# A change to a kernel

A Trainium2 kernel in raw Bass. Each change is traced through the code before it is run; then its result is given, and at the end why.

## The inputs

From the reference program:

~~~python
kernel_name = 'mk_prb_d1_jaxref_r8_1d46a1'
_drawn_inputs = setup_inputs
def setup_inputs(seed: int=0):
    np.random.seed(seed)
    _w = jnp.asarray
    def _L0_attn_setup():
        import jax, jax.numpy as jnp
        import numpy as np
        B, T, D = (2, 256, 256)
        QH, KVH = (16, 4)
        HD = D // QH
        def rotate_half(x):
            d = x.shape[-1] // 2
            return jnp.concatenate([-x[..., d:], x[..., :d]], axis=-1)
        def rope_tables(head_dim, seq_len, theta=10000.0):
            freqs = 1.0 / theta ** (jnp.arange(0, head_dim, 2, dtype=jnp.float32) / head_dim)
            t = jnp.arange(seq_len, dtype=jnp.float32)
            ang = t[:, None] * freqs[None, :]
            cos = jnp.tile(jnp.cos(ang), (1, 2))
            sin = jnp.tile(jnp.sin(ang), (1, 2))
            return (cos, sin)
        def apply_rope(x, cos, sin):
            c = cos[None, None, :, :]
            s = sin[None, None, :, :]
            return x * c + rotate_half(x) * s
        key = jax.random.key(seed)
        kx, kq, kk, kv, ko = jax.random.split(key, 5)
        scale = D ** (-0.5)
        return {'x': jax.random.normal(kx, (B, T, D), dtype=jnp.float32), 'wq': jax.random.normal(kq, (D, D), dtype=jnp.float32) * scale, 'wk': jax.random.normal(kk, (D, KVH * HD), dtype=jnp.float32) * scale, 'wv': jax.random.normal(kv, (D, KVH * HD), dtype=jnp.float32) * scale, 'wo': jax.random.normal(ko, (D, D), dtype=jnp.float32) * scale}
    _L0_attn_in = _L0_attn_setup()
    def _L0_ffn_setup():
        import jax, jax.numpy as jnp
        import numpy as np
        B, S, D, E, FF, TOPK = (4, 256, 256, 8, 64, 2)
        key = jax.random.key(seed)
        k0, k1, k2, k3, k4 = jax.random.split(key, 5)
        x = jax.random.normal(k0, (B, S, D), dtype=jnp.float32)
        router_w = jax.random.normal(k1, (E, D), dtype=jnp.float32) * 0.02
        w1 = jax.random.normal(k2, (E, D, FF), dtype=jnp.float32) * 0.02
        w2 = jax.random.normal(k3, (E, FF, D), dtype=jnp.float32) * 0.02
        w3 = jax.random.normal(k4, (E, D, FF), dtype=jnp.float32) * 0.02
        return {'x': x, 'router_w': router_w, 'w1': w1, 'w2': w2, 'w3': w3}
    _L0_ffn_in = _L0_ffn_setup()
    _d = {'L0_attn_x': _L0_attn_in['x'], 'L0_attn_wq': _L0_attn_in['wq'], 'L0_attn_wk': _L0_attn_in['wk'], 'L0_attn_wv': _L0_attn_in['wv'], 'L0_attn_wo': _L0_attn_in['wo'], 'L0_ffn_router_w': _L0_ffn_in['router_w'], 'L0_ffn_w1': _L0_ffn_in['w1'], 'L0_ffn_w2': _L0_ffn_in['w2'], 'L0_ffn_w3': _L0_ffn_in['w3']}
    _x0 = _d['L0_attn_x']
    _d['L0_attn_x'] = jax.random.normal(jax.random.fold_in(jax.random.key(seed), 1), (2, 1024, 256), dtype=_x0.dtype)
    del _x0
    return _d
def setup_inputs(seed=0):
    import zlib
    import numpy as np
    out = dict(_drawn_inputs(seed))
    spreads = {}
    factors = {'L0_ffn_router_w': 8.0,
     'L0_ffn_w1': 8.0,
     'L0_ffn_w2': 8.0,
     'L0_ffn_w3': 8.0,
     'L0_attn_wq': 2.777,
     'L0_attn_wk': 2.747}
    for name, (base, spread) in spreads.items():
        noise = np.random.default_rng([zlib.crc32(name.encode()), seed]).standard_normal(out[name].shape)
        drawn = base * np.exp(spread * noise) if base else spread * noise
        out[name] = jnp.asarray(drawn.astype(out[name].dtype))
    for name, factor in factors.items():
        out[name] = (out[name] * factor).astype(out[name].dtype)
    return out
~~~

## The kernel

This version passes the check below.

~~~python
from contextlib import ExitStack
import numpy as np
import concourse.bass as bass
from concourse import mybir
F32 = mybir.dt.float32
BF16 = mybir.dt.bfloat16
ALU = mybir.AluOpType
ACT = mybir.ActivationFunctionType
AX = mybir.AxisListType
P = 128
D = 256
KT = D // P
BATCH, SEQ = 2, 1024
TOKENS = BATCH * SEQ
TILES = TOKENS // P
LOADS = 4
HD = 16
QH, KVH = 16, 4
GRP = QH // KVH
QK_COLS = (QH + KVH) * HD
V_COL, R_COL = QK_COLS, QK_COLS + KVH * HD
E, FF = 8, 64
EF = E * FF
PROJ = R_COL + E
UNITS = BATCH * KVH
QT = SEQ // P
CHUNK = 512
CQ = CHUNK // P
CHUNKS = SEQ // CHUNK
TERMS = [(0, 0), (0, 1), (1, 0), (1, 1), (0, 2), (2, 0), (1, 2)]
SROWS = HD * len(TERMS)
CROWS = SROWS + 2
VW = 32
RING = 3
BANKS = 2
LN_EPS = 1e-5
BIG = 1e30
SLOTS = [(i, h, 2) for i in range(4) for h in (0, 2)] + [(i, h, 1) for i in range(4, QT) for h in range(GRP)]
HALF_END = [7, len(SLOTS) - 1]
GROUPS = [(c, kb) for c in range(CHUNKS) for n in range(CQ)
          for kb in (CQ * c + n, *range(c * n, c * (n + 1)))]
NS, NG = len(SLOTS), len(GROUPS)
STARTS = [min(n for n, g in enumerate(GROUPS) if g[0] == c) for c in range(CHUNKS)]
ENDS = [max(n for n, g in enumerate(GROUPS) if g[0] == c) for c in range(CHUNKS)]
def queries(c, kb):
    q0 = max(kb * P, c * CHUNK)
    return q0, (c + 1) * CHUNK - q0
def on_diagonal(g):
    return GROUPS[g][1] >= CQ * GROUPS[g][0]
SCORES = []
for _g, _group in enumerate(GROUPS):
    _n = queries(*_group)[1]
    _heads = CHUNK // _n if CHUNK % _n == 0 else 1
    SCORES += [(_g, j, _heads) for j in range(0, GRP, _heads)]
NT = len(SCORES)
TILES_TO = [sum(t[0] <= g for t in SCORES) for g in range(NG)]
MASKS = sum(on_diagonal(g) for g in range(NG))
MASKS_TO = [sum(on_diagonal(h) for h in range(g + 1)) for g in range(NG)]
FIRST = "mmmmmmmmmmtmmmmmmmmmmmmmm"
BODY = "smsmstsmsmssmsmspssmpssmsmspsmspkmtsmspsmsmsusspsmsmspssmmsspsmspsmsmspssmmppmku"
LAST = "ssgsssstssessegppsessespsspskesseussespssessepssespsecssepssepssespsepepku"
KINDS = dict(m="max", s="scores", p="product", k="take", u="untwist", t="turn", g="gates", e="experts", c="cast")
def plan(order):
    own = "s" in order
    steps = [("values",)] if own else []
    for at, kind in enumerate(order):
        n = order[:at].count(kind)
        steps.append((KINDS[kind], 1 - n if kind == "t" and own else n))
        if kind == "s" and n + 1 in TILES_TO and on_diagonal(SCORES[n][0]):
            steps.append(("mask", SCORES[n][0]))
        if kind == "m" and n in HALF_END:
            steps.append(("parts", HALF_END.index(n)))
    return steps
def build(nc, x, w_proj, wo, w1, w3, w2, cos, sin, out, parts):
    ctx = ExitStack()
    with ctx:
        def sb(name, shape, dt=F32):
            return ctx.enter_context(nc.sbuf_tensor(name, shape, dt))
        def sem(name):
            return ctx.enter_context(nc.semaphore(name))
        def views(flat, *shapes):
            got, at = [], 0
            for shape in shapes:
                n = int(np.prod(shape))
                names = "abc"[:len(shape)]
                got.append(flat[:, at:at + n].rearrange(f"p ({' '.join(names)}) -> p {' '.join(names)}",
                                                        **dict(zip(names, shape))))
                at += n
            return got
        ps = ctx.enter_context(nc.psum_tensor("ps", [P, 8, 512], F32))
        X = sb("X", [P, TILES, D])
        XNB = sb("XNB", [P, KT, TOKENS], BF16)
        WP = sb("WP", [P, KT, PROJ])
        WO = sb("WO", [P, KT, D])
        W1 = sb("W1", [P, KT, EF], BF16)
        W3 = sb("W3", [P, KT, EF], BF16)
        W2 = sb("W2", [P, EF // P, D], BF16)
        COS = sb("COS", [P, TILES, HD])
        SIN = sb("SIN", [P, TILES, HD])
        IDF = sb("IDF", [P, P])
        IDB = sb("IDB", [P, P], BF16)
        HIDE = sb("HIDE", [P, P], BF16)
        PART = sb("PART", [P, 3, 3, TOKENS], BF16)
        QS = sb("QS", [P, UNITS, GRP, SEQ], BF16)
        KS = sb("KS", [P, UNITS, SEQ], BF16)
        VA = sb("VA", [P, UNITS, QT, VW])
        RS = sb("RS", [P, TILES, E])
        GATE = sb("GATE", [P, TILES, E])
        STAT = sb("STAT", [P, TILES, 6])
        MV = sb("MV", [P, TILES, 2])
        VE = sb("VE", [P, TILES])
        RSTD = sb("RSTD", [P, TILES])
        NHALF = sb("NHALF", [P, TILES])
        EARLY = sb("EARLY", [P, RING * GRP * CHUNK])
        XN, XT, RC, RR, QK, R1 = views(EARLY[:], [2, D], [2, KT, P], *[[2, QK_COLS]] * 3, [2, 3 * P])
        PR, = views(EARLY[:], [RING, GRP, CHUNK])
        VS = sb("VS", [P, QT, VW])
        OA = sb("OA", [P, CHUNK])
        RCP = sb("RCP", [P, CQ, GRP])
        MX = sb("MX", [P, 2, CQ, GRP])
        MP = sb("MP", [P, 2, CQ, 2, GRP], BF16)
        MT = sb("MT", [2 * GRP, 2, CHUNK], BF16)
        AO, = views(PART[:].rearrange("p c a n -> p (c a n)").bitcast(F32), [UNITS, QT, GRP * HD])
        late = views(QS[:].rearrange("p u j n -> p (u j n)").bitcast(F32), *[[2, EF]] * 3, [TILES, EF // 2], [2, D], [2, KT, P])
        TH, HA, HG, HB, AC, AT = late
        HB = HB.rearrange("p t n -> p (t n)").bitcast(BF16).rearrange("p (t n) -> p t n", n=EF)
        HT, = views(EARLY[:].bitcast(BF16), [2, EF // P, P])
        RANK = sb("RANK", [P, E])
        G1, G2, HOT0, HOT1 = (sb(n, [P, TILES, E]) for n in ("G1", "G2", "HOT0", "HOT1"))
        TOP0, TOP1, FIRST_RANK, EX, P0, P1 = (sb(n, [P, TILES, 1]) for n in ("TOP0", "TOP1", "FIRST_RANK", "EX", "P0", "P1"))
        S1 = sb("S1", [P, KT, EF])
        S2 = S1[:].rearrange("p k (a n) -> p (k a) n", n=D)
        x_in = [sem(f"x_in{i}") for i in range(TILES // LOADS)]
        (w_in, wo_in, w1_in, w3_in, w2_in, tab_in) = map(
            sem, ("w_in", "wo_in", "w1_in", "w3_in", "w2_in", "tab_in"))
        (zeroed, made, ones, w_cast, passed) = map(sem, ("zeroed", "made", "ones", "w_cast", "passed"))
        (stat, mv, ve, rstd, xn, xt_ps, xt_sb, xb_sb, pj_ps, rot, v_taken, r_taken, qk, qt_ps, high, rest, mid, low) = map(
            sem, ("stat", "mv", "ve", "rstd", "xn", "xt_ps", "xt_sb", "xb_sb", "pj_ps", "rot", "v_taken", "r_taken", "qk",
                  "qt_ps", "high", "rest", "mid", "low"))
        (parts_out, stack_in, stacked) = map(sem, ("parts_out", "stack_in", "stacked"))
        (s_ps, s_max, m_high, m_parts, m_turned, m_taken, m_rows) = map(
            sem, ("s_ps", "s_max", "m_high", "m_parts", "m_turned", "m_taken", "m_rows"))
        (t_ps, probs, masked, v_set, pv, o_taken, o_turned, o_rcp, o_norm) = map(
            sem, ("t_ps", "probs", "masked", "v_set", "pv", "o_taken", "o_turned", "o_rcp", "o_norm"))
        (gstep, gdiff, gexp) = map(sem, ("gstep", "gdiff", "gexp"))
        (up_ps, tanhed, silu, gated, hidden, h_ps, h_sb, a_copied, a_ps, a_sb, out_ps, y_ready, y_out) = map(
            sem, ("up_ps", "tanhed", "silu", "gated", "hidden", "h_ps", "h_sb", "a_copied", "a_ps", "a_sb", "out_ps",
                  "y_ready", "y_out"))
        def after(eng, s, count):
            if not (isinstance(count, int) and count <= 0):
                eng.wait_ge(s, count)
        def wait_apart(eng, s, count):
            after(eng, s, count)
            if not isinstance(count, int):
                eng.sem_inc(passed, 1)
        def xt_bank(p):
            return ps[:, p, 0:D]
        def pj_bank(p):
            return ps[:, 2 + p, :]
        def qt_bank(p):
            return ps[:, 4 + p, 0:3 * P]
        def slot_banks(n):
            return ps[:, 2 * (n % 2):2 * (n % 2) + 2, :]
        def score_bank(n):
            return ps[:, 4 + n % BANKS, :]
        o_bank = ps[:, 6, :]
        turn_bank = ps[:, 7, :]
        turn_bf = ps[:, 7, :].bitcast(BF16)
        def a_bank(p):
            return ps[:, p, 0:D]
        def y_bank(p):
            return ps[:, 2 + p, 0:D]
        def h_bank(p):
            return ps[:, 4 + p, :].bitcast(BF16)[:, 0:EF]
        first_plan, body, last_plan = plan(FIRST), plan(BODY), plan(LAST)
        def over_lagged(eng, step, lead, lag, first):
            turns = (TILES - lead - first) // 2
            for t in range(-lead, first):
                step(t, t % 2)
            with eng.Fori(0, turns) as it:
                step(it * 2 + first, 0)
                step(it * 2 + first + 1, 1)
            for t in range(first + 2 * turns, TILES + lag):
                step(t, t % 2)
        def over_units(eng, step):
            step(first_plan, None, 0)
            with eng.Fori(0, UNITS - 1) as u:
                step(body, u, u + 1)
            step(last_plan, UNITS - 1, None)
        def has(t, lag):
            return not isinstance(t, int) or 0 <= t - lag < TILES
        block = ctx.enter_context(nc.Block())
        @block.sync
        def _(sp):
            for n in range(TILES // LOADS):
                tiles = slice(n * LOADS, (n + 1) * LOADS)
                sp.dma_start(X[:, tiles, :], x[n * LOADS * P:(n + 1) * LOADS * P, :].rearrange("(s p) d -> p s d", p=P)
                             ).then_inc(x_in[n], 16)
            sp.wait_ge(ones, 1)
            def store_parts(b):
                for c in range(CHUNKS):
                    n = b * CHUNKS + c
                    tokens = slice(n * CHUNK, (n + 1) * CHUNK)
                    sp.wait_ge(high, (n + 1) * CQ)
                    sp.wait_ge(mid, (n + 1) * CQ)
                    sp.wait_ge(low, (n + 1) * CQ)
                    sp.dma_start(parts[:, :, :, tokens].rearrange("c a p t -> p (c a) t"),
                                 PART[:, :, :, tokens].rearrange("p c a t -> p (c a) t")).then_inc(parts_out, 16)
            def load_stacks(b):
                sp.wait_ge(parts_out, (b + 1) * CHUNKS * 16)
                tokens = slice(b * SEQ, (b + 1) * SEQ)
                units = slice(b * KVH, (b + 1) * KVH)
                for n, (_, kp) in enumerate(TERMS):
                    sp.dma_start(KS[HD * n:HD * (n + 1), units, :],
                                 parts[kp, 2, 64:P, tokens].rearrange("(g d) t -> d g t", d=HD)).then_inc(stack_in, 16)
                for g0, g1 in ((0, 1), (1, KVH)):
                    for n, (qp, _) in enumerate(TERMS):
                        heads = parts[qp].rearrange("a (h d) t -> d (a h) t", d=HD)[:, GRP * g0:GRP * g1, tokens]
                        sp.dma_start(QS[HD * n:HD * (n + 1), b * KVH + g0:b * KVH + g1, :, :].rearrange("p u j t -> p (u j) t"),
                                     heads).then_inc(stack_in, 16)
                    sp.wait_ge(stack_in, 16 * len(TERMS) * (3 * b + 2 + g0))
                    sp.sem_inc(stacked, g1 - g0)
            store_parts(0)
            load_stacks(0)
            store_parts(1)
            def rows_of_maxima(v):
                for half in range(2):
                    wait_apart(sp, m_taken, v * 2 + half + 1)
                    for part in range(2):
                        dst = QS[SROWS + part:SROWS + part + 1, bass.ds(v, 1), :, half * CHUNK:(half + 1) * CHUNK]
                        sp.dma_start(dst.rearrange("p u j q -> p (u j) q"),
                                     MT[part * GRP:(part + 1) * GRP, half, :]).then_inc(m_rows, 16)
                    wait_apart(sp, m_rows, (v * 2 + half + 1) * 32)
            rows_of_maxima(0)
            load_stacks(1)
            with sp.Fori(1, UNITS) as v:
                rows_of_maxima(v)
            sp.wait_ge(w_cast, 2)
            sp.dma_start(S2, w2.rearrange("(k p) n -> p k n", p=P)).then_inc(w2_in, 16)
            with sp.Fori(0, TILES) as t:
                wait_apart(sp, y_ready, t + 1)
                sp.dma_start(out[bass.ds(t * P, P), :], X[:, bass.ds(t, 1), :].rearrange("p a d -> p (a d)")
                             ).then_inc(y_out, 16)
            sp.wait_ge(y_out, 16 * TILES)
        @block.gpsimd
        def _(pool):
            g = nc.gpsimd
            g.memset(IDF[:], 0.0).then_inc(zeroed, 1)
            g.memset(IDB[:], 0.0).then_inc(zeroed, 1)
            g.memset(HIDE[:], 0.0).then_inc(zeroed, 1)
            g.memset(NHALF[:], -0.5).then_inc(zeroed, 1)
            pool.wait_ge(zeroed, 4)
            for t in (IDF, IDB):
                g.affine_select(out=t[:], in_=t[:], compare_op=ALU.not_equal, fill=1.0, base=0,
                                pattern=[[-1, P]], channel_multiplier=1).then_inc(made, 1)
            g.affine_select(out=HIDE[:], in_=HIDE[:], compare_op=ALU.is_ge, fill=-BIG, base=0,
                            pattern=[[1, P]], channel_multiplier=-1).then_inc(made, 1)
            g.memset(VA[:, :, :, HD:VW], 1.0).then_inc(made, 1)
            for e in range(E):
                g.memset(RANK[:, e:e + 1], float(E - e)).then_inc(made, 1)
            for n in range(TILES // LOADS):
                tiles = slice(n * LOADS, (n + 1) * LOADS)
                pool.wait_ge(ve, n + 1)
                g.tensor_tensor(RSTD[:, tiles], VE[:, tiles], NHALF[:, tiles], ALU.pow).then_inc(rstd, 1)
            def step(t, p):
                if has(t, 1):
                    pool.wait_ge(rot, t)
                    after(pool, qt_ps, t - 2)
                    g.tensor_tensor(QK[:, 1 - p], RC[:, 1 - p], RR[:, 1 - p], ALU.add).then_inc(qk, 1)
                if has(t, 3):
                    pool.wait_ge(rest, t - 2)
                    pool.wait_ge(mid, t - 2)
                    tok = bass.ds((t - 3) * P, P)
                    g.tensor_tensor(PART[:, 2, :, tok], R1[:, 1 - p].rearrange("p (a n) -> p a n", n=P),
                                    PART[:, 1, :, tok], ALU.subtract).then_inc(low, 1)
            over_lagged(pool, step, 0, 3, 4)
            def unit(steps, u, v):
                for st in steps:
                    if st[0] == "values":
                        pool.wait_ge(pv, RING + u * NG)
                        pool.wait_ge(v_taken, TILES)
                        g.tensor_copy(VS[:], VA[:, bass.ds(u, 1), :, :].rearrange("p u k n -> p (u k) n")).then_inc(v_set, 1)
                    elif st[0] == "mask":
                        wait_apart(pool, probs, BANKS + u * NT + TILES_TO[st[1]])
                        blk = PR[:, st[1] % RING, :, 0:P]
                        g.affine_select(out=blk, in_=blk, compare_op=ALU.is_ge, fill=0.0, base=0,
                                        pattern=[[0, GRP], [1, P]], channel_multiplier=-1).then_inc(masked, 1)
                    elif st[0] == "parts":
                        half = st[1]
                        after(pool, m_turned, v * 2 + half - 1)
                        wait_apart(pool, s_max, v * NS + HALF_END[half] + 1)
                        g.tensor_copy(MP[:, half, :, 0, :], MX[:, half]).then_inc(m_high, 1)
                        pool.wait_ge(m_high, v * 2 + half + 1)
                        g.tensor_tensor(MP[:, half, :, 1, :], MX[:, half], MP[:, half, :, 0, :],
                                        ALU.subtract).then_inc(m_parts, 1)
                    elif st[0] == "experts":
                        t = st[1]
                        if t == 0:
                            pool.wait_ge(gstep, GATE_STEPS)
                        pool.wait_ge(hidden, t + 1)
                        g.tensor_tensor(HB[:, t].rearrange("p (e f) -> p e f", e=E),
                                        HG[:, t % 2].rearrange("p (e f) -> p e f", e=E),
                                        GATE[:, t, :].unsqueeze(2).broadcast_to([P, E, FF]), ALU.mult).then_inc(gated, 1)
            over_units(pool, unit)
        @block.scalar
        def _(act):
            a = nc.scalar
            act.dma_start(WP[:], w_proj.rearrange("(k p) n -> p k n", p=P)).then_inc(w_in, 16)
            act.dma_start(COS[:], cos).then_inc(tab_in, 16)
            act.dma_start(SIN[:], sin).then_inc(tab_in, 16)
            act.dma_start(S1[:], w1.rearrange("(k p) n -> p k n", p=P)).then_inc(w1_in, 16)
            act.dma_start(WO[:], wo.rearrange("(k p) n -> p k n", p=P)).then_inc(wo_in, 16)
            def step(t, p):
                if has(t, 1):
                    act.wait_ge(rot, t)
                    if isinstance(t, int) and t == 1:
                        act.wait_ge(made, 4)
                    b, kb = (t - 1) // QT, (t - 1) % QT
                    dst = VA[:, bass.ds(b * KVH, KVH), bass.ds(kb, 1), 0:HD]
                    a.copy(dst.rearrange("p g k d -> p g (k d)"),
                           pj_bank(1 - p)[:, V_COL:R_COL].rearrange("p (g d) -> p g d", g=KVH)).then_inc(v_taken, 1)
                    a.copy(RS[:, bass.ds(t - 1, 1), :].rearrange("p a e -> p (a e)"),
                           pj_bank(1 - p)[:, R_COL:PROJ]).then_inc(r_taken, 1)
                if has(t, -1):
                    act.wait_ge(xt_ps, t + 2)
                    after(act, pj_ps, t)
                    src = xt_bank(1 - p).rearrange("p (k n) -> p k n", k=KT)
                    a.copy(XT[:, 1 - p], src).then_inc(xt_sb, 1)
                    a.copy(XNB[:, :, bass.ds((t + 1) * P, P)], src).then_inc(xb_sb, 1)
                if has(t, 3):
                    act.wait_ge(rest, t - 2)
                    a.copy(PART[:, 1, :, bass.ds((t - 3) * P, P)],
                           R1[:, 1 - p].rearrange("p (a n) -> p a n", n=P)).then_inc(mid, 1)
                if has(t, 2):
                    act.wait_ge(qt_ps, t - 1)
                    a.copy(PART[:, 0, :, bass.ds((t - 2) * P, P)],
                           qt_bank(p).rearrange("p (a n) -> p a n", n=P)).then_inc(high, 1)
            over_lagged(act, step, 1, 3, 4)
            act.wait_ge(w1_in, 16)
            a.copy(W1[:], S1[:]).then_inc(w_cast, 1)
            act.wait_ge(w_cast, 1)
            act.dma_start(S1[:], w3.rearrange("(k p) n -> p k n", p=P)).then_inc(w3_in, 16)
            act.sem_inc(probs, BANKS)
            act.wait_ge(qt_ps, TILES)
            act.wait_ge(low, TILES)
            def unit(steps, u, v):
                for st in steps:
                    if st[0] == "scores":
                        g, j, heads = SCORES[st[1]]
                        _, n = queries(*GROUPS[g])
                        act.wait_ge(t_ps, u * NT + st[1] + 1)
                        act.wait_ge(pv, u * NG + g + 1)
                        a.activation(PR[:, g % RING, j:j + heads, 0:n],
                                     score_bank(st[1])[:, 0:heads * n].rearrange("p (h n) -> p h n", h=heads), ACT.Exp,
                                     scale=HD ** -0.5).then_inc(probs, 1)
                    elif st[0] == "take":
                        act.wait_ge(pv, RING + u * NG + ENDS[st[1]] + 1)
                        after(act, o_turned, u * CHUNKS + st[1])
                        a.copy(OA[:], o_bank).then_inc(o_taken, 1)
                    elif st == ("gates", 1):
                        act.wait_ge(gdiff, 1)
                        a.activation(EX[:], P0[:], ACT.Exp).then_inc(gexp, 1)
                    elif st[0] == "experts":
                        act.wait_ge(up_ps, st[1] + 1)
                        after(act, silu, st[1] - 1)
                        a.activation(TH[:, st[1] % 2], slot_banks(st[1])[:, 0, :], ACT.Tanh, scale=0.5).then_inc(tanhed, 1)
            over_units(act, unit)
            act.wait_ge(o_norm, UNITS * CHUNKS)
            def step_c(t, s):
                if has(t, -1):
                    after(act, a_ps, t)
                    b, i = (t + 1) // QT, (t + 1) % QT
                    src = AO[:, bass.ds(b * KVH, KVH), bass.ds(i, 1), :].rearrange("p g i n -> p g (i n)")
                    a.copy(AC[:, 1 - s].rearrange("p (g n) -> p g n", g=KVH), src).then_inc(a_copied, 1)
                if has(t, 0):
                    act.wait_ge(a_ps, t + 1)
                    after(act, out_ps, t - 1)
                    a.copy(AT[:, s], a_bank(s).rearrange("p (k n) -> p k n", n=P)).then_inc(a_sb, 1)
            over_lagged(act, step_c, 1, 0, 2)
        @block.vector
        def _(dve):
            v_ = nc.vector
            v_.memset(KS[96:P, :, :], 1.0).then_inc(ones, 1)
            def moments(n):
                dve.wait_ge(x_in[n], 16)
                tiles = range(n * LOADS, (n + 1) * LOADS)
                for t in tiles:
                    v_.bn_stats(STAT[:, t, :], X[:, t, :]).then_inc(stat, 1)
                for t in tiles:
                    dve.wait_ge(stat, t + 1)
                    v_.bn_aggr(MV[:, t, :], STAT[:, t, :]).then_inc(mv, 1)
                dve.wait_ge(mv, (n + 1) * LOADS)
                part = slice(n * LOADS, (n + 1) * LOADS)
                v_.tensor_scalar(VE[:, part].unsqueeze(2), MV[:, part, 1:2], LN_EPS, None, ALU.add).then_inc(ve, 1)
            moments(0)
            moments(1)
            def step(t, p):
                if has(t, -2):
                    if isinstance(t, int) and (t + 2) % LOADS <= 1:
                        dve.wait_ge(rstd, (t + 2) // LOADS + 1 if t < 3 else TILES // LOADS)
                    after(dve, xt_ps, t + 1)
                    v_.tensor_scalar(XN[:, p], X[:, bass.ds(t + 2, 1), :].rearrange("p a d -> p (a d)"),
                                     MV[:, bass.ds(t + 2, 1), 0:1].rearrange("p a n -> p (a n)"),
                                     RSTD[:, bass.ds(t + 2, 1)], ALU.subtract, ALU.mult).then_inc(xn, 1)
                if isinstance(t, int) and t == 0:
                    for n in range(2, TILES // LOADS):
                        moments(n)
                if has(t, 3):
                    dve.wait_ge(high, t - 2)
                    after(dve, low, t - 4)
                    v_.tensor_tensor(R1[:, 1 - p].rearrange("p (a n) -> p a n", n=P),
                                     qt_bank(1 - p).rearrange("p (a n) -> p a n", n=P),
                                     PART[:, 0, :, bass.ds((t - 3) * P, P)], ALU.subtract).then_inc(rest, 1)
                if has(t, 0):
                    dve.wait_ge(pj_ps, t + 1)
                    if isinstance(t, int) and t == 0:
                        dve.wait_ge(tab_in, 32)
                    after(dve, qk, t - 1)
                    heads = QH + KVH
                    pj = pj_bank(p)[:, 0:QK_COLS].rearrange("p (h d) -> p h d", h=heads)
                    rc = RC[:, p].rearrange("p (h d) -> p h d", h=heads)
                    rr = RR[:, p].rearrange("p (h d) -> p h d", h=heads)
                    half = HD // 2
                    def table(tab, a, b):
                        return tab[:, bass.ds(t, 1), a:b].broadcast_to([P, heads, b - a])
                    v_.tensor_tensor(rc, pj, table(COS, 0, HD), ALU.mult)
                    v_.tensor_tensor(rr[:, :, 0:half], pj[:, :, half:HD], table(SIN, 0, half), ALU.mult)
                    v_.tensor_tensor(rr[:, :, half:HD], pj[:, :, 0:half], table(SIN, half, HD), ALU.mult).then_inc(rot, 1)
            over_lagged(dve, step, 2, 3, 4)
            count = [0]
            def chain(op):
                count[0] += 1
                op.then_inc(gstep, 1)
                dve.wait_ge(gstep, count[0])
            rank = RANK[:].unsqueeze(1).broadcast_to([P, TILES, E])
            def wide(t):
                return t[:].broadcast_to([P, TILES, E])
            def best(scores, top, hot):
                chain(v_.tensor_reduce(top[:], scores[:], AX.X, ALU.max))
                chain(v_.tensor_tensor(G1[:], scores[:], wide(top), ALU.is_equal))
                chain(v_.tensor_tensor(G1[:], G1[:], rank, ALU.mult))
                chain(v_.tensor_reduce(FIRST_RANK[:], G1[:], AX.X, ALU.max))
                chain(v_.tensor_tensor(hot[:], G1[:], wide(FIRST_RANK), ALU.is_equal))
            def rank_experts():
                dve.wait_ge(r_taken, TILES)
                dve.wait_ge(made, 4 + E)
                best(RS, TOP0, HOT0)
                chain(v_.scalar_tensor_tensor(G2[:], HOT0[:], -BIG, RS[:], ALU.mult, ALU.add))
                best(G2, TOP1, HOT1)
                v_.tensor_tensor(P0[:], TOP1[:], TOP0[:], ALU.subtract).then_inc(gdiff, 1)
            def weigh_experts():
                dve.wait_ge(gexp, 1)
                chain(v_.tensor_scalar(P1[:], EX[:], 1.0, 2.0, ALU.add, ALU.mult))
                chain(v_.reciprocal(P0[:], P1[:]))
                chain(v_.tensor_tensor(P1[:], P0[:], EX[:], ALU.mult))
                chain(v_.tensor_tensor(HOT0[:], HOT0[:], wide(P0), ALU.mult))
                chain(v_.tensor_tensor(HOT1[:], HOT1[:], wide(P1), ALU.mult))
                chain(v_.tensor_tensor(GATE[:], HOT0[:], HOT1[:], ALU.add))
            def unit(steps, u, v):
                for st in steps:
                    if st[0] == "values" and steps is last_plan:
                        dve.wait_ge(w3_in, 16)
                        v_.tensor_copy(W3[:], S1[:]).then_inc(w_cast, 1)
                    elif st[0] == "max":
                        i, h0, heads = SLOTS[st[1]]
                        dve.wait_ge(s_ps, v * NS + st[1] + 1)
                        if st[1] in (0, HALF_END[0] + 1):
                            after(dve, m_parts, v * 2 + (st[1] > 0) - 1)
                        src = slot_banks(st[1])[:, :, 0:(i + 1) * P] if heads == 2 else \
                            slot_banks(st[1]).rearrange("p a n -> p (a n)")[:, 0:(i + 1) * P]
                        v_.tensor_reduce(MX[:, i // CQ, i % CQ, h0:h0 + heads], src, AX.X, ALU.max,
                                         negate=True).then_inc(s_max, 1)
                    elif st[0] == "turn":
                        w = u if st[1] else v
                        dve.wait_ge(m_turned, w * 2 + st[1] + 1)
                        after(dve, m_rows, (w * 2 + st[1] - 1) * 32)
                        v_.tensor_copy(MT[:, st[1], :], turn_bf[0:2 * GRP, 0:CHUNK]).then_inc(m_taken, 1)
                    elif st[0] == "untwist":
                        dve.wait_ge(o_turned, u * CHUNKS + st[1] + 1)
                        dve.wait_ge(parts_out, 16 * BATCH * CHUNKS)
                        src = turn_bank.rearrange("p (i j r) -> p i j r", i=CQ, j=GRP)
                        v_.reciprocal(RCP[:].unsqueeze(3), src[:, :, :, HD:HD + 1]).then_inc(o_rcp, 1)
                        dve.wait_ge(o_rcp, u * CHUNKS + st[1] + 1)
                        dst = AO[:, bass.ds(u, 1), st[1] * CQ:(st[1] + 1) * CQ, :].rearrange("p u i (j d) -> p (u i) j d", j=GRP)
                        v_.tensor_tensor(dst, src[:, :, :, 0:HD], RCP[:].unsqueeze(3).broadcast_to([P, CQ, GRP, HD]),
                                         ALU.mult).then_inc(o_norm, 1)
                    elif st == ("gates", 0):
                        rank_experts()
                    elif st == ("gates", 1):
                        weigh_experts()
                    elif st[0] == "experts":
                        t = st[1]
                        dve.wait_ge(tanhed, t + 1)
                        after(dve, hidden, t - 1)
                        v_.scalar_tensor_tensor(HA[:, t % 2], TH[:, t % 2], 1.0, slot_banks(t)[:, 0, :],
                                                ALU.add, ALU.mult).then_inc(silu, 1)
                        dve.wait_ge(silu, t + 1)
                        after(dve, gated, t - 1)
                        v_.tensor_tensor(HG[:, t % 2], HA[:, t % 2], slot_banks(t)[:, 1, :], ALU.mult).then_inc(hidden, 1)
                    elif st[0] == "cast":
                        dve.wait_ge(w2_in, 16)
                        v_.tensor_copy(W2[:], S2).then_inc(w_cast, 1)
            over_units(dve, unit)
            dve.wait_ge(pv, RING + UNITS * NG)
            def step_c(t, s):
                if has(t, 0):
                    dve.wait_ge(h_ps, t + 1)
                    after(dve, out_ps, t - 1)
                    v_.tensor_copy(HT[:, s], h_bank(s).rearrange("p (k n) -> p k n", n=P)).then_inc(h_sb, 1)
                if has(t, 1):
                    dve.wait_ge(out_ps, t)
                    y = X[:, bass.ds(t - 1, 1), :].rearrange("p a d -> p (a d)")
                    v_.tensor_tensor(y, y_bank(1 - s), y, ALU.add).then_inc(y_ready, 1)
            over_lagged(dve, step_c, 0, 1, 2)
        @block.tensor
        def _(pe):
            t_ = nc.tensor
            pe.wait_ge(made, 3)
            pe.wait_ge(w_in, 16)
            def step(t, p):
                if has(t, 0):
                    pe.wait_ge(xt_sb, t + 1)
                    after(pe, rot, t - 1)
                    after(pe, v_taken, t - 1)
                    after(pe, r_taken, t - 1)
                    for k in range(KT):
                        mm = t_.matmul(pj_bank(p)[:, 0:PROJ], XT[:, p, k, :], WP[:, k, :], start=(k == 0), stop=(k == KT - 1))
                    mm.then_inc(pj_ps, 1)
                if has(t, -2):
                    pe.wait_ge(xn, t + 3)
                    after(pe, xt_sb, t + 1)
                    after(pe, xb_sb, t + 1)
                    for k in range(KT):
                        mm = t_.transpose(xt_bank(p)[:, k * P:(k + 1) * P], XN[:, p, k * P:(k + 1) * P], IDF[:])
                    mm.then_inc(xt_ps, 1)
                if has(t, 2):
                    pe.wait_ge(qk, t - 1)
                    after(pe, rest, t - 3)
                    for n, col in enumerate((0, P, QK_COLS - P)):
                        mm = t_.transpose(qt_bank(p)[:, n * P:(n + 1) * P], QK[:, p, col:col + P], IDF[:])
                    mm.then_inc(qt_ps, 1)
            over_lagged(pe, step, 2, 2, 4)
            pe.sem_inc(pv, RING)
            pe.wait_ge(rot, TILES)
            pe.wait_ge(v_taken, TILES)
            pe.wait_ge(r_taken, TILES)
            pe.wait_ge(xb_sb, TILES)
            pe.wait_ge(rest, TILES)
            def unit(steps, u, v):
                if v is not None:
                    pe.wait_ge(stacked, v + 1)
                    pe.wait_ge(ones, 1)
                for at, st in enumerate(steps):
                    if st[0] == "max":
                        i, h0, heads = SLOTS[st[1]]
                        after(pe, s_max, v * NS + st[1] - 1)
                        for h in range(heads):
                            if heads == 2:
                                parts = [(slot_banks(st[1])[:, h, :], 0, (i + 1) * P)]
                            else:
                                parts = [(slot_banks(st[1])[:, n, :], n * 512, min(512, (i + 1) * P - n * 512)) for n in range(2)]
                            lhs = QS[0:SROWS, bass.ds(v, 1), h0 + h, i * P:(i + 1) * P].rearrange("p u q -> p (u q)")
                            for n, (bank, k0, width) in enumerate(parts):
                                last = n == len(parts) - 1
                                rhs = KS[0:SROWS, bass.ds(v, 1), k0:k0 + width].rearrange("p u q -> p (u q)")
                                mm = t_.matmul(bank[:, 0:width], lhs, rhs, start=True, stop=not last)
                            mm = t_.matmul(bank[:, width - P:width], HIDE[:], IDB[:], start=False, stop=True)
                        mm.then_inc(s_ps, 1)
                    elif st[0] == "turn":
                        pe.wait_ge(m_parts, (u if st[1] else v) * 2 + st[1] + 1)
                        bank_free(steps, at, u)
                        for i in range(CQ):
                            mm = t_.transpose(turn_bf[0:2 * GRP, i * P:(i + 1) * P],
                                              MP[:, st[1], i].rearrange("p a j -> p (a j)"), IDB[:])
                        mm.then_inc(m_turned, 1)
                    elif st[0] == "scores":
                        g, j, heads = SCORES[st[1]]
                        c, kb = GROUPS[g]
                        q0, n = queries(c, kb)
                        if g in STARTS and j == 0:
                            pe.wait_ge(m_rows, (u * 2 + c + 1) * 32)
                        pe.wait_ge(probs, u * NT + st[1] + 1)
                        lhs = KS[0:CROWS, bass.ds(u, 1), kb * P:(kb + 1) * P].rearrange("p u q -> p (u q)")
                        for h in range(heads):
                            rhs = QS[0:CROWS, bass.ds(u, 1), j + h, q0:q0 + n].rearrange("p u q -> p (u q)")
                            mm = t_.matmul(score_bank(st[1])[:, h * n:(h + 1) * n], lhs, rhs, start=True, stop=True)
                        mm.then_inc(t_ps, 1)
                    elif st[0] == "product":
                        g, (c, kb) = st[1], GROUPS[st[1]]
                        q0, n = queries(c, kb)
                        pe.wait_ge(probs, BANKS + u * NT + TILES_TO[g])
                        if on_diagonal(g):
                            pe.wait_ge(masked, u * MASKS + MASKS_TO[g])
                        if g in STARTS:
                            pe.wait_ge(v_set, u + 1)
                            after(pe, o_taken, u * CHUNKS + c)
                        o0 = q0 - c * CHUNK
                        for j in range(GRP):
                            mm = t_.matmul(o_bank[32 * j:32 * j + VW, o0:o0 + n], VS[:, kb, :], PR[:, g % RING, j, 0:n],
                                           start=(g in STARTS), stop=(g in ENDS), skip_group_check=True)
                        mm.then_inc(pv, 1)
                    elif st[0] == "untwist":
                        pe.wait_ge(o_taken, u * CHUNKS + st[1] + 1)
                        bank_free(steps, at, u)
                        for i in range(CQ):
                            mm = t_.transpose(turn_bank[:, i * P:(i + 1) * P], OA[:, i * P:(i + 1) * P], IDF[:])
                        mm.then_inc(o_turned, 1)
                    elif st[0] == "experts":
                        t = st[1]
                        if t == 0:
                            pe.wait_ge(w_cast, 2)
                            pe.wait_ge(s_max, UNITS * NS)
                        after(pe, hidden, t - 1)
                        for n, w in enumerate((W1, W3)):
                            for k in range(KT):
                                mm = t_.matmul(slot_banks(t)[:, n, :], XNB[:, k, t * P:(t + 1) * P], w[:, k, :],
                                               start=(k == 0), stop=(k == KT - 1))
                        mm.then_inc(up_ps, 1)
            def bank_free(steps, at, u):
                if u is None:
                    return
                turns = sum(s[0] == "turn" for s in steps[:at])
                twists = sum(s[0] == "untwist" for s in steps[:at])
                pe.wait_ge(m_taken, u * 2 + 1 + turns)
                after(pe, o_norm, u * CHUNKS + twists)
            over_units(pe, unit)
            pe.wait_ge(hidden, TILES)
            pe.wait_ge(probs, BANKS + UNITS * NT)
            pe.wait_ge(gated, TILES)
            pe.wait_ge(w_cast, 3)
            pe.wait_ge(wo_in, 16)
            def step_c(t, s):
                if has(t, 0):
                    after(pe, h_sb, t - 1)
                    for k in range(EF // P):
                        mm = t_.transpose(h_bank(s)[:, k * P:(k + 1) * P],
                                          HB[:, bass.ds(t, 1), k * P:(k + 1) * P].rearrange("p a n -> p (a n)"), IDB[:])
                    mm.then_inc(h_ps, 1)
                    pe.wait_ge(a_copied, t + 1)
                    after(pe, a_sb, t - 1)
                    for k in range(KT):
                        mm = t_.transpose(a_bank(s)[:, k * P:(k + 1) * P], AC[:, s, k * P:(k + 1) * P], IDF[:])
                    mm.then_inc(a_ps, 1)
                if has(t, 1):
                    pe.wait_ge(h_sb, t)
                    pe.wait_ge(a_sb, t)
                    after(pe, y_ready, t - 2)
                    for k in range(EF // P):
                        t_.matmul(y_bank(1 - s), HT[:, 1 - s, k, :], W2[:, k, :], start=(k == 0), stop=False)
                    for k in range(KT):
                        mm = t_.matmul(y_bank(1 - s), AT[:, 1 - s, k, :], WO[:, k, :], start=False, stop=(k == KT - 1))
                    mm.then_inc(out_ps, 1)
            over_lagged(pe, step_c, 0, 1, 2)
GATE_STEPS = 17
def kernel(L0_attn_x, L0_attn_wq, L0_attn_wk, L0_attn_wv, L0_attn_wo, L0_ffn_router_w, L0_ffn_w1, L0_ffn_w2, L0_ffn_w3):
    import concourse.bacc as bacc
    from concourse.bass_utils import run_bass_kernel_spmd
    freqs = (1.0 / np.float32(10000.0) ** (np.arange(0, HD, 2, dtype=np.float32) / np.float32(HD))).astype(np.float32)
    angle = (np.arange(SEQ, dtype=np.float32)[:, None] * freqs[None, :]).astype(np.float32)
    cos = np.tile(np.cos(angle), (BATCH, 2)).astype(np.float32)
    sin = np.tile(np.concatenate([-np.sin(angle), np.sin(angle)], axis=1), (BATCH, 1)).astype(np.float32)
    def by_tile(t):
        return np.ascontiguousarray(t.reshape(TILES, P, HD).transpose(1, 0, 2))
    arrays = {
        "x": np.asarray(L0_attn_x).reshape(TOKENS, D),
        "w_proj": np.concatenate([np.asarray(L0_attn_wq), np.asarray(L0_attn_wk), np.asarray(L0_attn_wv),
                                  np.asarray(L0_ffn_router_w).T], axis=1),
        "wo": np.asarray(L0_attn_wo),
        "w1": np.asarray(L0_ffn_w1).transpose(1, 0, 2).reshape(D, EF),
        "w3": np.asarray(L0_ffn_w3).transpose(1, 0, 2).reshape(D, EF),
        "w2": np.asarray(L0_ffn_w2).reshape(EF, D),
        "cos": by_tile(cos),
        "sin": by_tile(sin),
    }
    arrays = {n: np.ascontiguousarray(a) for n, a in arrays.items()}
    nc = bacc.Bacc("TRN2", target_bir_lowering=False, num_devices=1)
    ins = [nc.dram_tensor(n, a.shape, mybir.dt.from_np(a.dtype), kind="ExternalInput").ap() for n, a in arrays.items()]
    out = nc.dram_tensor("out", (TOKENS, D), F32, kind="ExternalOutput").ap()
    parts = nc.dram_tensor("parts", (3, 3, P, TOKENS), BF16, kind="Internal").ap()
    build(nc, *ins, out, parts)
    r = run_bass_kernel_spmd(nc, [arrays], core_ids=[0])
    return r.results[0]["out"].reshape(BATCH, SEQ, D)
~~~

## The check

Each version is built for the chip and then run in the instruction-level simulator with its race detector on. The run must end, and the outputs must be finite and agree with the reference within bounds. A version can fail by a data race, a semaphore race, a deadlock, NaN or inf, wrong values, a read of memory that it has not written, or a refusal by the build. The simulator fills memory that was never written with NaN and refuses most reads of bytes that still belong to an earlier tile.

## Change 1, to the kernel above

~~~diff
--- before.py
+++ after.py
@@ -232,6 +232,7 @@
                                      MT[part * GRP:(part + 1) * GRP, half, :]).then_inc(m_rows, 16)
                     wait_apart(sp, m_rows, (v * 2 + half + 1) * 32)
             rows_of_maxima(0)
+            sp.wait_ge(ones, 2)
             load_stacks(1)
             with sp.Fori(1, UNITS) as v:
                 rows_of_maxima(v)
@@ -274,6 +275,9 @@
                     g.tensor_tensor(PART[:, 2, :, tok], R1[:, 1 - p].rearrange("p (a n) -> p a n", n=P),
                                     PART[:, 1, :, tok], ALU.subtract).then_inc(low, 1)
             over_lagged(pool, step, 0, 3, 4)
+            pool.wait_ge(low, TILES)
+            g.memset(KS[96:P, KVH:UNITS, :], 1.0).then_inc(ones, 1)
+            pool.wait_ge(ones, 2)
             def unit(steps, u, v):
                 for st in steps:
                     if st[0] == "values":
@@ -380,7 +384,7 @@
         @block.vector
         def _(dve):
             v_ = nc.vector
-            v_.memset(KS[96:P, :, :], 1.0).then_inc(ones, 1)
+            v_.memset(KS[96:P, 0:KVH, :], 1.0).then_inc(ones, 1)
             def moments(n):
                 dve.wait_ge(x_in[n], 16)
                 tiles = range(n * LOADS, (n + 1) * LOADS)
@@ -549,7 +553,6 @@
             def unit(steps, u, v):
                 if v is not None:
                     pe.wait_ge(stacked, v + 1)
-                    pe.wait_ge(ones, 1)
                 for at, st in enumerate(steps):
                     if st[0] == "max":
                         i, h0, heads = SLOTS[st[1]]
~~~

### Trace

1. The diff, in order.
 - SP: `sp.wait_ge(ones, 2)` between `rows_of_maxima(0)` and `load_stacks(1)`.
 - Pool: after `over_lagged`, a wait `low >= TILES`, a memset of `KS[96:P, KVH:UNITS, :]` that increments `ones`, and `pool.wait_ge(ones, 2)`.
 - DVE: the first memset shrinks to `KS[96:P, 0:KVH, :]`.
 - PE: `pe.wait_ge(ones, 1)` leaves `unit`.

2. Coverage. `KS` is [128, 8, 1024] BF16, and KVH=4. DVE fills units 0..3 and Pool fills 4..7, on partitions 96..127. The halves are disjoint and together equal the old memset. SROWS=16*7=112 and CROWS=114, so the scores read rows 112 and 113, which must remain 1.0. Rows 96..111 are overwritten by term 6 of `load_stacks`. Each memset must precede that term in its batch.

3. Batch 0. SP runs `sp.wait_ge(ones, 1)` before `store_parts(0)` and `load_stacks(0)`; the latter writes units 0..3. Could Pool's increment satisfy this wait while DVE's memset is unfinished? Pool increments only after `low` = 16. Each `low` needs `rest`, which DVE increments in work issued after its memset. The Trainium skill's PSUM page says the VectorE queue is strict FIFO. The `rc` multiply, which has no increment of its own, is likewise published by the later `rot`. Thus `ones` goes 0, 1 (DVE), 2 (Pool), always in that order. Value 1 means DVE, and value 2 means both. The different producers do not make either wait ambiguous.

4. Batch 1. SP waits for `ones` = 2, then issues the DMAs into units 4..7. Pool's increment is attached to the memset itself, so it marks landed writes. The DMA into rows 96..111 of units 4..7 follows both memsets. The order for rows 96..111 is ones first, parts second.

5. PE without its wait. Unit v=0: `stacked >= 1` comes from SP after `stack_in >= 16*7*(0+2+0)=224`, that is, 7 K loads and 7 Q loads. SP had earlier waited for `ones >= 1`, so the DVE memset is ordered before PE by `ones` → SP → `stacked`. For v=1..3 the count is 4 after 336. Unit v=4 needs `stacked >= 5`, which SP gives only after `ones >= 2` and `stack_in >= 16*7*5=560`. Unit 7 needs 8, from the second increment of 3. Scores for unit u run one trip after the maxima of v=u, hence later still. Rows 112 and 113 are covered for every unit.

6. Could Pool's memset meet a PE read? When Pool fills units 4..7, PE can be working on units 0..3 only, since `stacked` cannot pass 4 before `ones` = 2. The partitions coincide but the bytes do not. No alias is built on `KS`: `AO` lies on `PART`, and the late buffers lie on `QS`.

7. Deadlock? Pool's `low` increments occur for t=3..18, lags giving tiles 0..15: 16 in all, equal to TILES. They need DVE, ACT and PE prologue work, none waiting on SP's new line. SP reaches `ones >= 2` after `rows_of_maxima(0)`, needing `m_taken` 1 and 2. `m_taken` = 1 comes from `first_plan` turn 0; 2 comes from body u=0, turn 1. That body needs v=1, so `stacked >= 2`, already supplied by `load_stacks(0)`. Its `parts` come from Pool after the memset, which depends on nothing from SP beyond the x loads. No cycle closes.

8. Same-engine neighbours. On Pool the memset follows the last `low` subtract, touching other bytes, and is followed by a wait for its completion. Next come `parts` or `values` work, none on `KS`. On SP the new constant wait stands beside `parts_out >= 64`, outside any loop. On PE the loop now opens with dynamic waits on `stacked`, `m_rows` and `probs`. The `turn` branch already has three dynamic waits in a row (`m_parts`, `m_taken`, `o_norm`).

9. Legality and values. The Pool memset writes SBUF, starts at partition 96, spans 32 partitions, and covers 4*1024 bf16 elements within the row. 1.0 is exact. The Trainium skill's GPSIMD page lists `memset` as a common operation. No space is added. The port sharing with DVE can only delay.

10. Weighing. The riskiest access is PE's read of `KS` rows 112..113 for units 4..7, now written by Pool. It is closed by `sp.wait_ge(ones, 2)` ahead of `load_stacks(1)` and `pe.wait_ge(stacked, v + 1)`. The residual doubt is how strictly the detector treats two producers on `ones`; step 3 orders them. The forecast is a pass.

Verdict before the run: it passes the check (chance of passing: 88 in 100).

### Result

The version passed the check.

## Why change 1 passed

A near version failed with a data race:

~~~text
RaceCondition: Serialization hazard (Pool instruction with Q7 core 6 writing SBUF partitions 96-111 then Pool instruction with Q7 core 0 writing SBUF partitions 96-111): the earlier instruction is Pool instruction #57 and engine Pool is only synchronized with Pool instructions through #55 when the current instruction issues; two Q7 cores both reading, or both writing, the same 16 SBUF partitions at the same time can corrupt data and hang the Pool engine (seen on trn2 hardware). Make the Pool engine wait for the earlier instruction's completion before it issues the current one.
Earlier instruction:
[cut]
~~~

From that version to this one:

~~~diff
--- before.py
+++ after.py
@@ -276,5 +276,7 @@
                                     PART[:, 1, :, tok], ALU.subtract).then_inc(low, 1)
             over_lagged(pool, step, 0, 3, 4)
+            pool.wait_ge(low, TILES)
             g.memset(KS[96:P, KVH:UNITS, :], 1.0).then_inc(ones, 1)
+            pool.wait_ge(ones, 2)
             def unit(steps, u, v):
                 for st in steps:
@@ -552,5 +554,4 @@
                 if v is not None:
                     pe.wait_ge(stacked, v + 1)
-                    pe.wait_ge(ones, 2)
                 for at, st in enumerate(steps):
                     if st[0] == "max":
~~~

The weakest place is the new Pool memset of `KS[96:P, KVH:UNITS, :]`. Q7 cores are counted from an operand's start partition, so core 0 serves partitions 96-111 there. In Pool instructions starting at partition 0, such as the `low` subtract, core 6 serves them. The Trainium skill's GPSIMD page says consecutive Pool instructions are no barrier between cores. The message adds that two cores writing the same 16 partitions at the same time can corrupt data and hang Pool; it speaks of partitions, not of bytes.

`pool.wait_ge(low, TILES)` makes all 16 `low` subtracts complete before the memset issues. `pool.wait_ge(ones, 2)` makes the memset complete before the following copies into `MP` and `VS`, which start at partition 0.

The near version lacked both waits. Its message has core 6 writing 96-111, then core 0 writing 96-111, with Pool synchronized only through #55 while the earlier instruction is #57. The pair is not named by operand; it is likely the last `low` subtract and the memset. That ties the message to the `low` wait. A version with only the wait after the memset missing was not run.

The data order also holds: SP waits for `ones` to reach 2 before `load_stacks(1)`, and PE reads units 4 to 7 only after `stacked` reaches 5.

On a chip. No chip run of this version is shown, and a pass in the simulator leaves that open.

The trace in hindsight. The forecast was right. Steps 3 to 5 decide the data order: `ones` rises to 1 and then 2, and `stacked` reaches 5 only after 560 on `stack_in`. Step 8 looked at the right neighbours, "touching other bytes", and noted the wait after the memset, but never asked which Q7 cores serve partitions 96-111. Bytes do not decide that hazard. Step 10 therefore names a different access as the riskiest. The result settles its doubt about two producers on `ones` for this checker only.

To carry over. When a Pool instruction with a nonzero start partition is added beside ones that start at 0, map the Q7 cores from each operand's start and check for a completion wait on both sides, even if the bytes are disjoint.
